# A change to a kernel

A Trainium2 kernel in Tile. Each change is traced through the code before it is run; then its result is given, and at the end why.

## The inputs

From the reference program:

~~~python
kernel_name = 'mk_seq_postln_d1_jaxref_r2_3c4de4'
_drawn_inputs = setup_inputs
def setup_inputs(seed: int=0):
    np.random.seed(seed)
    _w = jnp.asarray
    def _L0_attn_setup():
        import jax, jax.numpy as jnp
        import numpy as np
        B, S, D_IN, D_H = (8, 1024, 512, 512)
        LR = 0.01
        key = jax.random.key(seed)
        ks = jax.random.split(key, 6)
        return {'in_seq': jax.random.normal(ks[0], (B, S, D_IN), jnp.float32), 'theta_K': jax.random.normal(ks[1], (D_H, D_IN), jnp.float32) * 0.02, 'theta_V': jax.random.normal(ks[2], (D_H, D_IN), jnp.float32) * 0.02, 'theta_Q': jax.random.normal(ks[3], (D_H, D_IN), jnp.float32) * 0.02, 'W0': jax.random.normal(ks[4], (D_H, D_H), jnp.float32) * 0.02, 'b0': jnp.zeros((D_H,), jnp.float32)}
    _L0_attn_in = _L0_attn_setup()
    def _L0_ffn_setup():
        import jax, jax.numpy as jnp
        import numpy as np
        E = 8
        K = 2
        key = jax.random.key(seed)
        ks = jax.random.split(key, 8)
        B, T, d = (4, 1024, 512)
        h = 4 * d // E
        s = 0.02
        X = jax.random.normal(ks[0], (B, T, d), jnp.float32)
        routing_W = jax.random.normal(ks[1], (E, d), jnp.float32) * s
        expert_bias = jnp.zeros((E,), jnp.float32)
        sW1 = jax.random.normal(ks[2], (d, h), jnp.float32) * s
        sb1 = jnp.zeros((h,), jnp.float32)
        sW2 = jax.random.normal(ks[3], (h, d), jnp.float32) * s
        sb2 = jnp.zeros((d,), jnp.float32)
        rW1 = jax.random.normal(ks[4], (E, d, h), jnp.float32) * s
        rb1 = jnp.zeros((E, h), jnp.float32)
        rW2 = jax.random.normal(ks[5], (E, h, d), jnp.float32) * s
        rb2 = jnp.zeros((E, d), jnp.float32)
        return dict(X=X, routing_W=routing_W, expert_bias=expert_bias, sW1=sW1, sb1=sb1, sW2=sW2, sb2=sb2, rW1=rW1, rb1=rb1, rW2=rW2, rb2=rb2)
    _L0_ffn_in = _L0_ffn_setup()
    _d = {'L0_attn_in_seq': _L0_attn_in['in_seq'], 'L0_attn_theta_K': _L0_attn_in['theta_K'], 'L0_attn_theta_V': _L0_attn_in['theta_V'], 'L0_attn_theta_Q': _L0_attn_in['theta_Q'], 'L0_attn_W0': _L0_attn_in['W0'], 'L0_attn_b0': _L0_attn_in['b0'], 'L0_ffn_routing_W': _L0_ffn_in['routing_W'], 'L0_ffn_expert_bias': _L0_ffn_in['expert_bias'], 'L0_ffn_sW1': _L0_ffn_in['sW1'], 'L0_ffn_sb1': _L0_ffn_in['sb1'], 'L0_ffn_sW2': _L0_ffn_in['sW2'], 'L0_ffn_sb2': _L0_ffn_in['sb2'], 'L0_ffn_rW1': _L0_ffn_in['rW1'], 'L0_ffn_rb1': _L0_ffn_in['rb1'], 'L0_ffn_rW2': _L0_ffn_in['rW2'], 'L0_ffn_rb2': _L0_ffn_in['rb2']}
    _x0 = _d['L0_attn_in_seq']
    _d['L0_attn_in_seq'] = jax.random.normal(jax.random.fold_in(jax.random.key(seed), 1), (2, 4096, 512), dtype=_x0.dtype)
    del _x0
    return _d
def setup_inputs(seed=0):
    import zlib
    import numpy as np
    out = dict(_drawn_inputs(seed))
    spreads = {'L0_attn_b0': (0.0, 0.1),
     'L0_ffn_expert_bias': (0.0, 0.1),
     'L0_ffn_sb1': (0.0, 0.506),
     'L0_ffn_sb2': (0.0, 0.1),
     'L0_ffn_rb1': (0.0, 0.324),
     'L0_ffn_rb2': (0.0, 0.1)}
    factors = {'L0_attn_theta_K': 3.154, 'L0_attn_theta_V': 3.217}
    for name, (base, spread) in spreads.items():
        noise = np.random.default_rng([zlib.crc32(name.encode()), seed]).standard_normal(out[name].shape)
        drawn = base * np.exp(spread * noise) if base else spread * noise
        out[name] = jnp.asarray(drawn.astype(out[name].dtype))
    for name, factor in factors.items():
        out[name] = (out[name] * factor).astype(out[name].dtype)
    return out
~~~

## The kernel

This version passes the check below.

~~~python
from contextlib import ExitStack
import concourse.bass as bass
import concourse.tile as tile
from concourse import mybir
from concourse.masks import make_identity
from concourse._compat import with_exitstack
F32 = mybir.dt.float32
BF16 = mybir.dt.bfloat16
I32 = mybir.dt.int32
AF = mybir.ActivationFunctionType
ALU = mybir.AluOpType
AX = mybir.AxisListType
P = 128
LR = 0.01
EPS = 1e-5
SB = 32
HB = SB // 2
NB = P // SB
K = 2
GROUPS = (23, 8)
NW = 3
KQ_PACE, X_PACE, C_PACE = 1.0, 0.5, 5.0
PREP, INVERT = 12.0, 95.0
SKIP = 1 << 20
PSUM = bass.MemoryType.PSUM
def interleave(parts):
    live = [[0.0, total, gen] for total, gen in parts]
    while live:
        part = min(live, key=lambda p: p[0] / p[1])
        try:
            part[0] += next(part[2])
        except StopIteration:
            live.remove(part)
def part_of(gen, amount):
    done = 0.0
    while done < amount:
        try:
            n = next(gen)
        except StopIteration:
            return
        done += n
        yield n
def tile_order(n):
    starts = [0]
    for i in range(NW - 1):
        starts.append(starts[-1] + len(range(i, n, NW)))
    return [starts[k % NW] + k // NW for k in range(n)]
@with_exitstack
def postln_block(ctx: ExitStack, tc: tile.TileContext, x, xT, thK, thV, thQ, w0, b0, masks, blk,
                 unit, order, rw, eb, w1s, b1s, w2s, b2s, b2e, wcat, out):
    nc = tc.nc
    B, S, D = x.shape
    NCH = S // P
    DC = D // P
    E = rw.shape[1]
    HF = w1s.shape[1]
    HC = HF // P
    T = B * P
    O2, OB1, OB2 = DC * HF, DC * HF + HC * D, DC * HF + HC * D + HC
    WROW = OB2 + D
    assert sum(GROUPS) == NCH - 1 and wcat.shape[1] == WROW
    BETA = 2.0 * LR / D
    const = ctx.enter_context(tc.tile_pool(name="const", bufs=1))
    xtp = ctx.enter_context(tc.tile_pool(name="xtp", bufs=2))
    xp = ctx.enter_context(tc.tile_pool(name="xp", bufs=3))
    kqp = ctx.enter_context(tc.tile_pool(name="kqp", bufs=2))
    prepp = ctx.enter_context(tc.tile_pool(name="prepp", bufs=2))
    stepp = ctx.enter_context(tc.tile_pool(name="stepp", bufs=2))
    ytp = ctx.enter_context(tc.tile_pool(name="ytp", bufs=1))
    hp = ctx.enter_context(tc.tile_pool(name="hp", bufs=1))
    gp = ctx.enter_context(tc.tile_pool(name="gp", bufs=2))
    cp = ctx.enter_context(tc.tile_pool(name="cp", bufs=2))
    plp = ctx.enter_context(tc.tile_pool(name="plp", bufs=1))
    sm = ctx.enter_context(tc.tile_pool(name="sm", bufs=2))
    invp = ctx.enter_context(tc.tile_pool(name="invp", bufs=1))
    dram = ctx.enter_context(tc.tile_pool(name="dram", bufs=2, space=bass.MemoryType.DRAM))
    ps_p = ctx.enter_context(tc.tile_pool(name="ps_p", bufs=2, space=PSUM))
    ps_s = ctx.enter_context(tc.tile_pool(name="ps_s", bufs=3, space=PSUM))
    ps_f = ctx.enter_context(tc.tile_pool(name="ps_f", bufs=3, space=PSUM))
    xT_t, x_t = {}, {}
    def load_xT(c):
        xT_t[c] = xtp.tile([P, DC, B, P], F32, tag="xT", name=f"xT_{c}")
        nc.sync.dma_start(out=xT_t[c], in_=xT[c])
    def load_x(c):
        x_t[c] = xp.tile([P, B, D], F32, tag="x", name=f"x_{c}")
        nc.sync.dma_start(out=x_t[c],
                          in_=x[:, c * P:(c + 1) * P, :].rearrange("s p d -> p s d"))
    load_xT(0)
    def weight(src, name):
        t = const.tile([P, DC, D], F32, tag=name, name=name)
        nc.sync.dma_start(out=t, in_=src.rearrange("(c p) e -> p c e", p=P))
        return t
    thK_sb = weight(thK, "thK")
    thQ_sb = weight(thQ, "thQ")
    ident = const.tile([P, P], F32, tag="ident", name="ident")
    make_identity(nc, ident)
    ones = const.tile([P, P], F32, tag="ones", name="ones")
    nc.gpsimd.memset(ones, 1.0)
    mask = const.tile([P, 2, P], F32, tag="mask", name="mask")
    nc.sync.dma_start(out=mask, in_=masks)
    blk_sb = const.tile([P, NB], F32, tag="blk", name="blk")
    nc.sync.dma_start(out=blk_sb, in_=blk)
    unit_sb = const.tile([P, 2, SB], F32, tag="unit", name="unit")
    nc.sync.dma_start(out=unit_sb, in_=unit)
    load_xT(1)
    nthV_sb = weight(thV, "thV")
    nc.scalar.mul(nthV_sb, nthV_sb, -1.0)
    W = []
    brep = []
    for s in range(B):
        W.append(weight(w0, f"W{s}"))
        bt = const.tile([P, D], F32, tag=f"brep{s}", name=f"brep{s}")
        nc.sync.dma_start(out=bt, in_=b0.partition_broadcast(P))
        brep.append(bt)
    load_x(0)
    load_x(1)
    rw_sb = const.tile([P, DC, E], F32, tag="rw", name="rw")
    nc.sync.dma_start(out=rw_sb, in_=rw.rearrange("(c p) e -> p c e", p=P))
    eb_sb = const.tile([P, E], F32, tag="eb", name="eb")
    nc.sync.dma_start(out=eb_sb, in_=eb.partition_broadcast(P))
    b1_sb = const.tile([P, HC], F32, tag="b1", name="b1")
    nc.sync.dma_start(out=b1_sb, in_=b1s)
    b2_sb = const.tile([P, D], F32, tag="b2", name="b2")
    nc.sync.dma_start(out=b2_sb, in_=b2s.partition_broadcast(P))
    b1e_sb = const.tile([P, E, HC], F32, tag="b1e", name="b1e")
    nc.sync.dma_start(out=b1e_sb, in_=wcat[:, OB1:OB2].rearrange("(e p) h -> p e h", p=P))
    w1_sb = const.tile([P, DC, HF], F32, tag="w1", name="w1")
    nc.sync.dma_start(out=w1_sb, in_=w1s.rearrange("(c p) h -> p c h", p=P))
    w2_sb = const.tile([P, HC, D], F32, tag="w2", name="w2")
    nc.sync.dma_start(out=w2_sb, in_=w2s.rearrange("(c p) d -> p c d", p=P))
    wbuf = []
    for i in range(NW):
        wbuf.append(const.tile([P, WROW], F32, tag=f"wb{i}", name=f"wb{i}"))
    lower = const.tile([P, E, E], F32, tag="lower", name="lower")
    nc.vector.memset(lower, 0.0)
    for e in range(1, E):
        nc.vector.memset(lower[:, e, 0:e], 1.0)
    def counted(name, n, step, base=0, per_partition=0):
        i = plp.tile([P, n], I32, tag="iota", name=f"i_{name}")
        nc.gpsimd.iota(i, pattern=[[step, n]], base=base, channel_multiplier=per_partition)
        t = const.tile([P, n], F32, tag=name, name=name)
        nc.vector.tensor_copy(t, i)
        return t
    NGM = max(GROUPS)
    NTM = K * B * NGM + E - 1
    row_p = counted("row_p", 1, 0, 0, 1)
    by_time = const.tile([P, len(GROUPS), NTM], F32, tag="by_time", name="by_time")
    nc.sync.dma_start(out=by_time, in_=order[:, 0:NTM].partition_broadcast(P))
    time_p = const.tile([P, len(GROUPS)], F32, tag="time_p", name="time_p")
    nc.sync.dma_start(out=time_p, in_=order[:, 0:P].rearrange("g p -> p g"))
    by_128 = counted("by_128", B * NGM, P)
    code = counted("code", B * NGM, P, 0, 1)
    kk = const.tile([P, K, E], F32, tag="kk", name="kk")
    for k in range(K):
        nc.vector.memset(kk[:, k, :], float(k))
    before = const.tile([P, P], BF16, tag="before", name="before")
    nc.vector.tensor_tensor(before, mask[:, 1, :], ident, ALU.subtract)
    ones16 = const.tile([P, P], BF16, tag="ones16", name="ones16")
    nc.vector.memset(ones16, 1.0)
    class Group:
        def __init__(self, g, c0, n):
            self.g, self.c0, self.n = g, c0, n
            self.rows = n * T
            self.cap = self.rows
            self.tiles = K * self.rows // P + E - 1
            self.order = tile_order(self.tiles)
        def begin(self):
            g = self.g
            def d(tag, shape):
                return dram.tile(shape, F32, tag=f"{tag}{g}", name=f"{tag}{g}", bufs=1)
            self.y, self.base = d("gy", [self.rows, D]), d("gb", [self.rows, D])
            self.table = d("gt", [E * self.cap, 1])
            self.ex = d("ge", [self.tiles * P, D])
            zero = plp.tile([P, E * self.cap // P], F32, tag="big", name=f"zero{g}")
            nc.vector.memset(zero, 0.0)
            nc.sync.dma_start(out=self.table.rearrange("(p n) o -> p (n o)", p=P), in_=zero)
            def t(tag, shape, dt=F32):
                return plp.tile(shape, dt, tag=f"{tag}{g}", name=f"{tag}{g}")
            i = plp.tile([P, E], I32, tag="iota", name=f"i_first{g}")
            nc.gpsimd.iota(i, pattern=[[self.cap, E]], base=0, channel_multiplier=0)
            self.first = t("first", [P, E])
            nc.vector.tensor_copy(self.first, i)
            self.next = t("next", [P, E])
            nc.vector.tensor_copy(self.next, self.first)
            self.cw = t("cw", [P, self.n, B, K])
            self.row = t("row", [P, self.n, B, K])
            self.widx = t("widx", [P, self.tiles], I32)
            self.gidx = t("gidx", [P, self.tiles], I32)
            self.sidx = t("sidx", [P, self.n, B, K], I32)
    groups, of_step = [], {}
    for g, n in enumerate(GROUPS):
        groups.append(Group(g, sum(GROUPS[:g]), n))
        for i in range(n):
            of_step[groups[g].c0 + i] = groups[g]
    def layernorm(t, tag, c, s, scalar=False):
        st = sm.tile([P, 6], F32, tag=tag + "st", name=f"{tag}st_{c}_{s}")
        nc.vector.bn_stats(st, t[:, s, :])
        mv = sm.tile([P, 2], F32, tag=tag + "mv", name=f"{tag}mv_{c}_{s}", bufs=3)
        nc.vector.bn_aggr(mv, st)
        rstd = sm.tile([P, 1], F32, tag=tag + "rs", name=f"{tag}rs_{c}_{s}", bufs=3)
        nc.vector.tensor_scalar(rstd, mv[:, 1:2], EPS, None, ALU.add)
        nc.scalar.activation(rstd, rstd, AF.Sqrt)
        yield
        nc.vector.reciprocal(rstd, rstd)
        if scalar:
            shift = sm.tile([P, 1], F32, tag=tag + "sh", name=f"{tag}sh_{c}_{s}")
            nc.vector.tensor_scalar(shift, mv[:, 0:1], rstd, -1.0, ALU.mult, ALU.mult)
            nc.scalar.activation(t[:, s, :], t[:, s, :], AF.Identity, bias=shift, scale=rstd)
        else:
            nc.vector.tensor_scalar(t[:, s, :], t[:, s, :], mv[:, 0:1], rstd,
                                    ALU.subtract, ALU.mult)
        yield
    prepared = {}
    def prep(c):
        xt = xT_t[c]
        KQ = kqp.tile([P, DC, B, 2, P], F32, tag="kq", name=f"kq_{c}")
        for j, th in enumerate((thK_sb, thQ_sb)):
            for ec in range(0, DC, 2):
                ps = ps_p.tile([P, 2, B, P], F32, tag="pp", name=f"pkq_{c}_{j}_{ec}")
                for i in range(2):
                    for dc in range(DC):
                        nc.tensor.matmul(
                            ps[:, i].rearrange("p s t -> p (s t)"),
                            th[:, dc, (ec + i) * P:(ec + i + 1) * P],
                            xt[:, dc].rearrange("p s t -> p (s t)"),
                            start=(dc == 0), stop=(dc == DC - 1))
                    yield KQ_PACE
                for i in range(2):
                    nc.scalar.copy(KQ[:, ec + i, :, j, :], ps[:, i])
        A1 = prepp.tile([P, B, P], F32, tag="A1", name=f"A1_{c}", bufs=1)
        AQ = prepp.tile([P, B, P], F32, tag="AQ", name=f"AQ_{c}")
        for s in range(B):
            ps = ps_p.tile([P, 2, P], F32, tag="pp", name=f"pa_{c}_{s}")
            for ec in range(DC):
                nc.tensor.matmul(ps.rearrange("p j t -> p (j t)"), KQ[:, ec, s, 0, :],
                                 KQ[:, ec, s].rearrange("p j t -> p (j t)"),
                                 start=(ec == 0), stop=(ec == DC - 1))
            nc.vector.tensor_scalar(A1[:, s, :], ps[:, 0, :], 1.0, -BETA, ALU.add, ALU.mult)
            nc.vector.scalar_tensor_tensor(AQ[:, s, :], ps[:, 1, :], 1.0, mask[:, 1, :],
                                           ALU.add, ALU.mult)
            yield KQ_PACE
        dL = dram.tile([NB, B, SB, SB], F32, tag="dL", name=f"dL_{c}")
        for q in range(NB):
            r = slice(q * SB, (q + 1) * SB)
            nc.sync.dma_start(out=dL[q].rearrange("s i j -> i s j"), in_=A1[r, :, r])
        M = prepp.tile([P, B, P], F32, tag="M", name=f"M_{c}", bufs=1)
        nc.gpsimd.tensor_tensor(M, A1, mask[:, 0:1, :].broadcast_to([P, B, P]), ALU.mult)
        L = invp.tile([P, SB, SB], F32, tag="L", name=f"L_{c}")
        for q in range(NB):
            nc.sync.dma_start(
                out=L[q * SB:(q + 1) * SB].rearrange("p i j -> p (i j)"),
                in_=dL[q].rearrange("s i j -> s (i j)")[None].broadcast_to([HB, B, SB * SB]))
        X = invp.tile([P, 2, SB], F32, tag="X", name=f"X_{c}")
        nc.gpsimd.tensor_copy(X, unit_sb)
        prepared[c] = KQ, AQ, M, L, X
    def invert(c):
        M, L, X = prepared[c][2:]
        for j in range(SB - 1):
            for h in range(2):
                if j >= h * HB:
                    nc.vector.scalar_tensor_tensor(X[:, h, j + 1:], L[:, j + 1:, j],
                                                   X[:, h, j:j + 1], X[:, h, j + 1:],
                                                   ALU.mult, ALU.add)
            if j % 2 == 1 or j >= HB:
                yield X_PACE
        dX = dram.tile([NB, 2, HB * B, SB], F32, tag="dX", name=f"dX_{c}")
        for q in range(NB):
            nc.sync.dma_start(out=dX[q].rearrange("h p i -> p h i"), in_=X[q * SB:(q + 1) * SB])
        CT = invp.tile([P, B, SB], F32, tag="CT", name=f"CT_{c}")
        nc.sync.dma_start(out=CT, in_=dX.rearrange("q h (k s) i -> (q h k) s i", s=B))
        yield C_PACE
        C = invp.tile([P, B, SB], F32, tag="C", name=f"C_{c}")
        nc.vector.transpose(C.rearrange("p s j -> p (s j)"), CT.rearrange("p s j -> p (s j)"))
        DD = []
        for n, t in (("D", C), ("DT", CT)):
            d = prepp.tile([P, B, NB, SB], F32, tag=n, name=f"{n}_{c}", bufs=1)
            nc.vector.tensor_tensor(d, t[:, :, None, :].broadcast_to([P, B, NB, SB]),
                                    blk_sb[:, None, :, None].broadcast_to([P, B, NB, SB]),
                                    ALU.mult)
            DD.append(d.rearrange("p s q j -> p s (q j)"))
        prepared[c] = *prepared[c][:2], M, DD[0], DD[1]
        yield 1.0
    def join(c):
        M, D_, DT = prepared.pop(c)[2:]
        ps = ps_p.tile([P, B, P], F32, tag="pp", name=f"pn_{c}")
        for s in range(B):
            nc.tensor.matmul(ps[:, s, :], M[:, s, :], D_[:, s, :], start=True, stop=True)
        N = prepp.tile([P, B, P], F32, tag="N", name=f"N_{c}", bufs=1)
        nc.scalar.copy(N, ps)
        yield None
        Z = DT
        for l in range(1, NB):
            ps = ps_p.tile([P, B, P], F32, tag="pp", name=f"pz_{c}_{l}")
            for s in range(B):
                nc.tensor.matmul(ps[:, s, :], N[:, s, :], Z[:, s, :], start=True, stop=True)
            Z = prepp.tile([P, B, P], F32, tag="Z", name=f"Z_{c}_{l}", bufs=2)
            nc.vector.tensor_tensor(Z, ps, DT, ALU.add)
            yield Z
    normed = {}
    def step(c):
        KQ, AQ = prepared[c][:2]
        xt, xc = xT_t.pop(c), x_t.pop(c)
        y = xc
        R, F, K, norm = [], [], [], []
        for s in range(B):
            ps = ps_s.tile([P, D], F32, tag="ps", name=f"pr_{c}_{s}")
            for dc in range(DC):
                nc.tensor.matmul(ps, xt[:, dc, s, :], nthV_sb[:, dc, :],
                                 start=(dc == 0), stop=False)
                if dc % 2 == 1:
                    if s > 0:
                        Y = next(levels)
                    yield 2.0
            for ec in range(DC):
                nc.tensor.matmul(ps, KQ[:, ec, s, 0, :], W[s][:, ec, :],
                                 start=False, stop=(ec == DC - 1))
                if ec == 1:
                    if s > 0:
                        Y = next(levels)
                    yield 2.0
            r = stepp.tile([P, D], F32, tag="R", name=f"R_{c}_{s}")
            nc.vector.tensor_tensor(r, ps, brep[s], ALU.add)
            R.append(r)
            nc.gpsimd.tensor_tensor(xc[:, s, :], xc[:, s, :], brep[s], ALU.add)
            if s == 0:
                levels = join(c)
            else:
                Y = next(levels)
            yield 2.5
        for s in range(B):
            ps = ps_s.tile([P, DC, P], F32, tag="ps", name=f"pk_{c}_{s}")
            for ec in range(DC):
                nc.tensor.transpose(ps[:, ec, :], KQ[:, ec, s, 0, :], ident)
            k = stepp.tile([P, DC, P], F32, tag="K", name=f"K_{c}_{s}")
            nc.scalar.copy(k, ps)
            K.append(k)
        yield 2.0
        for s in range(B):
            ps = ps_s.tile([P, D], F32, tag="ps", name=f"pe_{c}_{s}")
            nc.tensor.matmul(ps, Y[:, s, :], R[s], start=True, stop=True)
            f = stepp.tile([P, D], F32, tag="F", name=f"F_{c}_{s}")
            nc.scalar.mul(f, ps, -BETA)
            F.append(f)
            yield 1.0
        for s in range(B):
            ps = ps_s.tile([P, D], F32, tag="ps", name=f"po_{c}_{s}")
            for ec in range(DC):
                nc.tensor.matmul(ps, KQ[:, ec, s, 1, :], W[s][:, ec, :],
                                 start=(ec == 0), stop=False)
                if ec == 1:
                    yield 2.0
            nc.tensor.matmul(ps, AQ[:, s, :], F[s], start=False, stop=True)
            nc.vector.tensor_tensor(y[:, s, :], ps, xc[:, s, :], ALU.add)
            yield 3.0
            for ec in range(DC):
                ps = ps_s.tile([P, D], F32, tag="ps", name=f"pw_{c}_{s}_{ec}")
                nc.tensor.matmul(ps, K[s][:, ec, :], F[s], start=True, stop=True)
                nc.vector.tensor_tensor(W[s][:, ec, :], ps, W[s][:, ec, :], ALU.add)
                yield 1.0
            ps = ps_s.tile([P, D], F32, tag="ps", name=f"pb_{c}_{s}")
            nc.tensor.matmul(ps, ones, F[s], start=True, stop=True)
            nc.vector.tensor_tensor(brep[s], ps, brep[s], ALU.add)
            yield 1.0
            norm.append(layernorm(y, "a", c, s))
            next(norm[s])
            if s == B - 1:
                next(norm[0])
            yield 0.1
        normed[c] = y, norm[B - 1]
    def router(c, yT):
        def small(tag, shape=(P, B, E), bufs=1):
            return sm.tile(list(shape), F32, tag=tag, name=f"{tag}_{c}", bufs=bufs)
        ps = ps_f.tile([P, B, E], F32, tag="pf", name=f"pl_{c}")
        for s in range(B):
            for dc in range(DC):
                nc.tensor.matmul(ps[:, s, :], yT[:, dc, s, :], rw_sb[:, dc, :],
                                 start=(dc == 0), stop=(dc == DC - 1))
        lg = small("lg")
        nc.vector.tensor_tensor(lg, ps, eb_sb[:, None, :].broadcast_to([P, B, E]), ALU.add)
        u = small("u")
        nc.vector.scalar_tensor_tensor(u, lg, -1.0, lg, ALU.mult, ALU.min)
        nc.scalar.activation(u, u, AF.Exp)
        yield
        w = small("w")
        nc.vector.tensor_scalar(w, u, 1.0, None, ALU.add)
        lnw = small("lnw")
        nc.scalar.activation(lnw, w, AF.Ln)
        rank = small("rank")
        full = [P, B, E, E]
        other = lg[:, :, None, :].broadcast_to(full)
        own = lg[:, :, :, None].broadcast_to(full)
        gt = small("gt", full)
        nc.vector.tensor_tensor(gt, other, own, ALU.is_gt)
        eq = small("eq", full)
        nc.vector.tensor_tensor(eq, other, own, ALU.is_equal)
        nc.vector.tensor_tensor(eq, eq, lower[:, None].broadcast_to(full), ALU.mult)
        nc.vector.tensor_tensor(gt, gt, eq, ALU.add)
        nc.vector.tensor_reduce(rank, gt, AX.X, ALU.add)
        yield
        wm = small("wm")
        nc.vector.tensor_scalar(wm, w, -1.0, None, ALU.add)
        z = small("z")
        nc.vector.tensor_scalar(z, wm, 0.0, None, ALU.is_equal)
        nc.vector.tensor_tensor(lnw, lnw, z, ALU.add)
        nc.vector.tensor_tensor(wm, wm, z, ALU.add)
        nc.vector.reciprocal(wm, wm)
        nc.vector.tensor_tensor(lnw, lnw, wm, ALU.mult)
        nc.vector.tensor_tensor(lnw, lnw, u, ALU.mult)
        act = small("act")
        nc.vector.scalar_tensor_tensor(act, lg, 0.0, lnw, ALU.max, ALU.add)
        nc.scalar.activation(act, act, AF.Sqrt)
        if c not in of_step:
            nc.vector.scalar_tensor_tensor(act, rank, K - 0.5, act, ALU.is_lt, ALU.mult)
            yield act
            return
        gr = of_step[c]
        j = c - gr.c0
        chosen = sm.tile([P, B, E], BF16, tag="chosen", name=f"chosen_{c}")
        nc.vector.tensor_scalar(chosen, rank, K - 0.5, None, ALU.is_lt)
        sel = small("sel", (P, B, K, E))
        full = [P, B, K, E]
        nc.vector.tensor_tensor(sel, rank[:, :, None, :].broadcast_to(full),
                                kk[:, None, :, :].broadcast_to(full), ALU.is_equal)
        yield
        ps = ps_f.tile([P, 2, B, E], F32, tag="pf", name=f"pq_{c}")
        for s in range(B):
            nc.tensor.matmul(ps[:, 0, s], before, chosen[:, s], start=True, stop=(s == 0))
            for r in range(s):
                nc.tensor.matmul(ps[:, 0, s], ones16, chosen[:, r], start=False,
                                 stop=(r == s - 1))
        for s in range(B):
            nc.tensor.matmul(ps[:, 1, 0], ones16, chosen[:, s], start=(s == 0),
                             stop=(s == B - 1))
        yield
        place = small("place")
        nc.vector.tensor_tensor(place, ps[:, 0],
                                gr.next[:, None, :].broadcast_to([P, B, E]), ALU.add)
        nc.vector.tensor_tensor(gr.next, ps[:, 1, 0], gr.next, ALU.add)
        for what, to in ((place, gr.row), (act, gr.cw)):
            v = small("selv", (P, B, K, E))
            nc.vector.tensor_tensor(v, sel, what[:, :, None, :].broadcast_to(full), ALU.mult)
            nc.vector.tensor_reduce(to[:, j], v, AX.X, ALU.add)
        ri = sm.tile([P, B, K], I32, tag="ri", name=f"ri_{c}")
        nc.vector.tensor_copy(ri, gr.row[:, j])
        for s in range(B):
            for k in range(K):
                nc.gpsimd.indirect_dma_start(
                    out=gr.table, out_offset=bass.IndirectOffsetOnAxis(ap=ri[:, s, k:k + 1], axis=0),
                    in_=code[:, j * B + s:j * B + s + 1], in_offset=None,
                    bounds_check=E * gr.cap - 1, oob_is_err=False)
    def shared(c):
        gr = of_step.get(c)
        if gr and c == gr.c0:
            gr.begin()
        y, norm = normed.pop(c)
        next(norm)
        yield 1.5
        yT = ytp.tile([P, DC, B, P], F32, tag="yT", name=f"yT_{c}")
        for dc in range(0, DC, 2):
            ps = ps_f.tile([P, 2, B, P], F32, tag="pf", name=f"pt_{c}_{dc}")
            for s in range(B):
                for i in range(2):
                    nc.tensor.transpose(ps[:, i, s, :], y[:, s, (dc + i) * P:(dc + i + 1) * P],
                                        ident)
            nc.scalar.copy(yT[:, dc:dc + 2].rearrange("p i s t -> p (i s t)"),
                           ps.rearrange("p i s t -> p (i s t)"))
        if gr:
            rows = slice((c - gr.c0) * T, (c - gr.c0 + 1) * T)
            nc.sync.dma_start(out=gr.y[rows].rearrange("(s p) d -> p s d", p=P), in_=y)
        yield 1.0
        routing = router(c, yT)
        next(routing)
        yield 1.5
        for s in range(B):
            nc.gpsimd.tensor_tensor(y[:, s, :], y[:, s, :], b2_sb, ALU.add)
        ps = ps_f.tile([P, HC, T], F32, tag="pf", name=f"ph_{c}")
        h = hp.tile([P, HC, B, P], F32, tag="h", name=f"h_{c}")
        for hc in range(HC):
            cf = next(routing)
            for dc in range(DC):
                nc.tensor.matmul(ps[:, hc, :], w1_sb[:, dc, hc * P:(hc + 1) * P],
                                 yT[:, dc].rearrange("p s t -> p (s t)"),
                                 start=(dc == 0), stop=(dc == DC - 1))
            nc.scalar.activation(h[:, hc].rearrange("p s t -> p (s t)"), ps[:, hc, :],
                                 AF.Silu, bias=b1_sb[:, hc:hc + 1])
            yield 2.0
        next(routing, None)
        yield 0.5
        if not gr:
            ps = ps_f.tile([E, B, P], F32, tag="pf", name=f"pct_{c}")
            for s in range(B):
                nc.tensor.transpose(ps[:, s, :], cf[:, s, :], ident)
            cfT = stepp.tile([E, B, P], F32, tag="K", name=f"cfT_{c}")
            nc.scalar.copy(cfT, ps)
            b2e_sb = stepp.tile([E, D], F32, tag="K", name="b2e")
            nc.sync.dma_start(out=b2e_sb, in_=b2e)
            yield 1.0
        for s in range(B):
            ps = ps_f.tile([P, D], F32, tag="pf", name=f"py_{c}_{s}")
            for hc in range(HC):
                nc.tensor.matmul(ps, h[:, hc, s, :], w2_sb[:, hc, :], start=(hc == 0),
                                 stop=(hc == HC - 1 and gr is not None))
            if not gr:
                nc.tensor.matmul(ps, cfT[:, s, :], b2e_sb, start=False, stop=True)
            nc.vector.tensor_tensor(y[:, s, :], ps, y[:, s, :], ALU.add)
            if s == B - 1:
                next(routing, None)
            yield 2.0
        if not gr:
            last.extend((y, yT, cf))
            return
        nc.sync.dma_start(out=gr.base[rows].rearrange("(s p) d -> p s d", p=P), in_=y)
        if c == gr.c0 + gr.n - 1:
            yield from plan(gr)
    last, dense_w = [], []
    def dense_weights(n):
        for _ in range(n):
            e = len(dense_w)
            if e < 2 + 1 + B:
                t = (thK_sb, thQ_sb, nthV_sb, *W)[e].rearrange("p c d -> p (c d)")
            elif e == E - 1:
                t = wbuf[0][:, 0:OB1]
            else:
                t = kqp.tile([P, DC * D], F32, tag="kq", name=f"wd_{e}")
            nc.sync.dma_start(out=t, in_=wcat[e * P:(e + 1) * P, 0:OB1])
            dense_w.append(t)
    def dense(c):
        y, yT, cf = last
        h_e = {}
        for e in range(E + 1):
            if e < E:
                w = dense_w[e]
                h_e[e] = stepp.tile([P, HC, T], F32, tag="F", name=f"hd_{e}")
                for hc in range(HC):
                    ps = ps_f.tile([P, T], F32, tag="pf", name=f"pd_{e}_{hc}")
                    for dc in range(DC):
                        nc.tensor.matmul(ps, w[:, dc * HF + hc * P:dc * HF + (hc + 1) * P],
                                         yT[:, dc].rearrange("p s t -> p (s t)"),
                                         start=(dc == 0), stop=(dc == DC - 1))
                    nc.scalar.activation(h_e[e][:, hc, :], ps, AF.Silu,
                                         bias=b1e_sb[:, e, hc:hc + 1])
                    yield 2.0
            if e > 0:
                w, h = dense_w[e - 1], h_e.pop(e - 1)
                for s in range(B):
                    ps = ps_f.tile([P, D], F32, tag="pf", name=f"pyd_{e}_{s}")
                    for hc in range(HC):
                        nc.tensor.matmul(ps, h[:, hc, s * P:(s + 1) * P],
                                         w[:, O2 + hc * D:O2 + (hc + 1) * D],
                                         start=(hc == 0), stop=(hc == HC - 1))
                    nc.vector.scalar_tensor_tensor(y[:, s, :], ps, cf[:, s, e - 1:e], y[:, s, :],
                                                   ALU.mult, ALU.add)
                    if e == E:
                        for _ in layernorm(y, "d", c, s, scalar=True):
                            pass
                        nc.sync.dma_start(out=out[s, c * P:(c + 1) * P, :], in_=y[:, s, :])
                    yield 2.0
    def plan(gr):
        NT, CAP, g = gr.tiles, gr.cap, gr.g
        def tmp(tag, shape, name=None, dt=F32):
            return plp.tile(shape, dt, tag=tag, name=f"{name or tag}_{g}")
        count = tmp("count", [P, E])
        nc.vector.tensor_tensor(count, gr.next, gr.first, ALU.subtract)
        full = [P, E, CAP // P]
        more = tmp("big", full, "more")
        nc.vector.tensor_tensor(more, by_128[:, None, 0:CAP // P].broadcast_to(full),
                                count[:, :, None].broadcast_to(full), ALU.is_lt)
        tiles = tmp("tiles", [P, E])
        nc.vector.tensor_reduce(tiles, more, AX.X, ALU.add)
        low = tmp("low", [P, E, E])
        nc.vector.tensor_tensor(low, lower, tiles[:, None, :].broadcast_to([P, E, E]), ALU.mult)
        upto = tmp("upto", [P, E])
        nc.vector.tensor_reduce(upto, low, AX.X, ALU.add)
        nc.vector.tensor_tensor(upto, upto, tiles, ALU.add)
        past = tmp("past", [P, E])
        nc.vector.tensor_scalar(past, upto, time_p[:, g:g + 1], None, ALU.is_le)
        r = tmp("r", [P, 2])
        nc.vector.tensor_reduce(r[:, 0:1], past, AX.X, ALU.add)
        nc.vector.tensor_tensor(past, past, tiles, ALU.mult)
        nc.vector.tensor_reduce(r[:, 1:2], past, AX.X, ALU.add)
        nc.vector.scalar_tensor_tensor(r[:, 0:1], r[:, 0:1], float(CAP // P), time_p[:, g:g + 1],
                                       ALU.mult, ALU.add)
        nc.vector.tensor_tensor(r[:, 0:1], r[:, 0:1], r[:, 1:2], ALU.subtract)
        nc.vector.tensor_scalar(r[:, 0:1], r[:, 0:1], float(E * CAP // P - 1), None, ALU.min)
        r32 = tmp("r32", [P, 1], dt=I32)
        nc.vector.tensor_copy(r32, r[:, 0:1])
        codes = tmp("codes", [NT, P])
        nc.gpsimd.indirect_dma_start(
            out=codes, out_offset=None, in_=gr.table.rearrange("(r n) o -> r (n o)", n=P),
            in_offset=bass.IndirectOffsetOnAxis(ap=r32[0:NT, 0:1], axis=0),
            bounds_check=E * CAP // P - 1, oob_is_err=False)
        yield 0.2
        full = [P, NT, E]
        over = tmp("big", full, "over")
        nc.vector.tensor_tensor(over, by_time[:, g, 0:NT, None].broadcast_to(full),
                                upto[:, None, :].broadcast_to(full), ALU.is_ge)
        wr = tmp("wr", [P, NT])
        nc.vector.tensor_reduce(wr, over, AX.X, ALU.add)
        nc.vector.tensor_scalar(wr, wr, float(E - 1), float(P), ALU.min, ALU.mult)
        nc.vector.tensor_scalar(wr, wr, row_p, None, ALU.add)
        has = tmp("has", [P, NT - NW])
        nc.vector.tensor_tensor(has, wr[:, NW:], wr[:, :NT - NW], ALU.is_equal)
        nc.vector.tensor_copy(gr.widx[:, 0:NW], wr[:, 0:NW])
        nc.vector.scalar_tensor_tensor(gr.widx[:, NW:], has, float(SKIP), wr[:, NW:],
                                       ALU.mult, ALU.add)
        step = tmp("step", [P, E - 1])
        nc.vector.tensor_scalar(step, tiles[:, 0:E - 1], float(P), float(-CAP),
                                ALU.mult, ALU.add)
        n = gr.n * B * K
        full = [P, n, E - 1]
        rows = gr.row.rearrange("p n s k -> p (n s k)")
        adj = tmp("big", full, "adj")
        nc.vector.tensor_tensor(adj, rows[:, :, None].broadcast_to(full),
                                gr.first[:, None, 1:].broadcast_to(full), ALU.is_ge)
        nc.vector.tensor_tensor(adj, adj, step[:, None, :].broadcast_to(full), ALU.mult)
        sl = tmp("sl", [P, n])
        nc.vector.tensor_reduce(sl, adj, AX.X, ALU.add)
        nc.vector.tensor_tensor(gr.sidx.rearrange("p n s k -> p (n s k)"), sl, rows, ALU.add)
        yield 8.0
        ps = ps_f.tile([P, NT], F32, tag="pf", name=f"pc_{g}")
        nc.tensor.transpose(ps, codes, ident[0:NT, 0:NT])
        nc.vector.tensor_copy(gr.gidx, ps)
        yield 0.2
    def routed(gr):
        NT = gr.tiles
        g_t, gT, h_t = {}, {}, {}
        def tokens(k):
            g_t[k] = gp.tile([P, D], F32, tag="g", name=f"g_{gr.g}_{k}", bufs=3)
            nc.gpsimd.indirect_dma_start(
                out=g_t[k], out_offset=None, in_=gr.y,
                in_offset=bass.IndirectOffsetOnAxis(ap=gr.gidx[:, k:k + 1], axis=0),
                bounds_check=gr.rows - 1, oob_is_err=False)
        def weights(k):
            nc.gpsimd.indirect_dma_start(
                out=wbuf[k % NW], out_offset=None, in_=wcat,
                in_offset=bass.IndirectOffsetOnAxis(ap=gr.widx[:, k:k + 1], axis=0),
                bounds_check=E * P - 1, oob_is_err=False)
        def turn(k):
            ps = ps_f.tile([P, DC, P], F32, tag="pf", name=f"pg_{gr.g}_{k}")
            t = g_t.pop(k)
            for dc in range(DC):
                nc.tensor.transpose(ps[:, dc, :], t[:, dc * P:(dc + 1) * P], ident)
            gT[k] = gp.tile([P, DC, P], F32, tag="gT", name=f"gT_{gr.g}_{k}")
            nc.scalar.copy(gT[k], ps)
        def hidden(k):
            w, t = wbuf[k % NW], gT.pop(k)
            ps = ps_f.tile([P, HC, P], F32, tag="pf", name=f"phe_{gr.g}_{k}")
            for hc in range(HC):
                for dc in range(DC):
                    nc.tensor.matmul(ps[:, hc, :], w[:, dc * HF + hc * P:dc * HF + (hc + 1) * P],
                                     t[:, dc, :], start=(dc == 0), stop=(dc == DC - 1))
            h_t[k] = gp.tile([P, HC, P], F32, tag="he", name=f"he_{gr.g}_{k}")
            for hc in range(HC):
                nc.scalar.activation(h_t[k][:, hc, :], ps[:, hc, :], AF.Silu,
                                     bias=w[:, OB1 + hc:OB1 + hc + 1])
        def second(k):
            w, h = wbuf[k % NW], h_t.pop(k)
            ps = ps_f.tile([P, D], F32, tag="pf", name=f"pye_{gr.g}_{k}")
            for hc in range(HC):
                nc.tensor.matmul(ps, h[:, hc, :], w[:, O2 + hc * D:O2 + (hc + 1) * D],
                                 start=(hc == 0), stop=(hc == HC - 1))
            o = gp.tile([P, D], F32, tag="o", name=f"o_{gr.g}_{k}")
            nc.vector.tensor_tensor(o, ps, w[:, OB2:OB2 + D], ALU.add)
            v = gr.order[k]
            nc.sync.dma_start(out=gr.ex[v * P:(v + 1) * P], in_=o)
        for k in range(NW):
            tokens(k)
            weights(k)
        yield 4.5
        for k in range(-2, NT):
            if k >= -1 and k + 4 < NT:
                tokens(k + 4)
            if k + 2 < NT:
                turn(k + 2)
                yield 0.5
            if 0 <= k + 1 < NT:
                hidden(k + 1)
                yield 2.0
            if k >= 0:
                second(k)
                if k + NW < NT:
                    weights(k + NW)
                yield 2.0
    def collect(gr):
        got = {}
        def fetch(j):
            c = gr.c0 + j
            acc = cp.tile([P, B, D], F32, tag="acc", name=f"acc_{c}")
            nc.sync.dma_start(out=acc,
                              in_=gr.base[j * T:(j + 1) * T].rearrange("(s p) d -> p s d", p=P))
            z = []
            for s in range(B):
                for k in range(K):
                    t = cp.tile([P, D], F32, tag=f"z{s}{k}", name=f"z_{c}_{s}_{k}")
                    nc.gpsimd.indirect_dma_start(
                        out=t, out_offset=None, in_=gr.ex,
                        in_offset=bass.IndirectOffsetOnAxis(ap=gr.sidx[:, j, s, k:k + 1], axis=0),
                        bounds_check=gr.tiles * P - 1, oob_is_err=False)
                    z.append(t)
            got[j] = acc, z
        fetch(0)
        yield 2.0
        for j in range(gr.n):
            c = gr.c0 + j
            if j + 1 < gr.n:
                fetch(j + 1)
            acc, z = got.pop(j)
            norm = []
            for s in range(B):
                for k in range(K):
                    nc.vector.scalar_tensor_tensor(acc[:, s, :], z[s * K + k],
                                                   gr.cw[:, j, s, k:k + 1], acc[:, s, :],
                                                   ALU.mult, ALU.add)
                    yield 0.8
                norm.append(layernorm(acc, "f", c, s, scalar=True))
                next(norm[s])
                yield 0.4
                if s > 0:
                    next(norm[s - 1])
            next(norm[B - 1])
            nc.sync.dma_start(out=out[:, c * P:(c + 1) * P, :].rearrange("s p d -> p s d"),
                              in_=acc)
    TILE, COLLECT, SHARED, PLAN, DENSE = 4.5, 4.0, 15.0, 10.0, 64.0
    a, b = groups
    tiles = [routed(gr) for gr in groups]
    collects = [collect(gr) for gr in groups]
    spread = range(b.c0 + 1, NCH - 4)
    ahead = prep(1)
    ctx.enter_context(tc.manual_schedule(engines={mybir.EngineType.PE, mybir.EngineType.DVE}))
    interleave([(PREP, prep(0))])
    interleave([(INVERT, invert(0)), (9 * KQ_PACE, part_of(ahead, 9 * KQ_PACE))])
    for c in range(NCH):
        parts = [(43.0, step(c))]
        if c + 1 < NCH:
            parts.append((PREP - 9 * KQ_PACE, ahead) if c == 0 else (PREP, prep(c + 1)))
        if c > 0:
            parts.append((INVERT, invert(c)))
        if c > 0:
            amount = SHARED + (PLAN if c in (b.c0, NCH - 1) else 0.0)
            parts.append((amount * (2 if c == NCH - 1 else 1), shared(c - 1)))
        if c in spread:
            amount = a.tiles * TILE / len(spread) + 1.0
            parts.append((amount, part_of(tiles[0], amount)))
        if c > spread[-1]:
            amount = 5 * COLLECT
            parts.append((amount, part_of(collects[0], amount)))
        interleave(parts)
        if c + 2 < NCH:
            load_xT(c + 2)
            load_x(c + 2)
        if c == NCH - 2:
            dense_weights(2)
    dense_weights(1 + B + 2)
    next(tiles[1])
    interleave([(b.tiles * TILE, tiles[1]), (60.0, shared(NCH - 1)),
                ((a.n - 20) * COLLECT, collects[0])])
    dense_weights(E - len(dense_w))
    interleave([(DENSE, dense(NCH - 1)), (b.n * COLLECT, collects[1])])
def _masks(np):
    i, j = np.arange(P)[:, None], np.arange(P)[None, :]
    mask = np.stack([i // SB < j // SB, i <= j], 1)
    blk = i // SB == np.arange(NB)[None, :]
    k = np.arange(P)[:, None, None] % SB // 2
    unit = np.arange(SB)[None, None, :] == np.array([0, HB])[None, :, None] + k
    return mask.astype(np.float32), blk.astype(np.float32), unit.astype(np.float32)
def kernel(**inputs):
    import numpy as np
    import concourse.bacc as bacc
    from concourse.bass_utils import run_bass_kernel_spmd
    a = {k.removeprefix("L0_"): np.asarray(v) for k, v in inputs.items()}
    x = a["attn_in_seq"]
    B, S, D = x.shape
    H = a["ffn_sW1"].shape[1]
    E = a["ffn_rW1"].shape[0]
    def rows(w):
        return w.reshape(E, w.shape[1] // P, P, w.shape[2]).transpose(0, 2, 1, 3).reshape(E, P, -1)
    wcat = np.concatenate(
        [rows(a["ffn_rW1"]), rows(a["ffn_rW2"]),
         a["ffn_rb1"].reshape(E, H // P, P).transpose(0, 2, 1),
         np.broadcast_to(a["ffn_rb2"][:, None, :], (E, P, D))], 2).reshape(E * P, -1)
    mask, blk, unit = _masks(np)
    tiles = [K * n * B + E - 1 for n in GROUPS]
    order = np.array([tile_order(n) + [0] * (max(max(tiles), P) - n) for n in tiles], np.float32)
    arrays = {
        "x": x,
        "xT": x.reshape(B, S // P, P, D // P, P).transpose(1, 4, 3, 0, 2),
        "thK": a["attn_theta_K"].T,
        "thV": a["attn_theta_V"].T,
        "thQ": a["attn_theta_Q"].T,
        "w0": a["attn_W0"].T,
        "b0": a["attn_b0"],
        "masks": mask,
        "blk": blk,
        "unit": unit,
        "order": order,
        "rw": a["ffn_routing_W"].T,
        "eb": a["ffn_expert_bias"],
        "w1": a["ffn_sW1"],
        "b1": a["ffn_sb1"].reshape(H // P, P).T,
        "w2": a["ffn_sW2"],
        "b2": a["ffn_sb2"],
        "b2e": a["ffn_rb2"],
        "wcat": wcat,
    }
    arrays = {f"{k}_in": np.ascontiguousarray(v) for k, v in arrays.items()}
    nc = bacc.Bacc("TRN2", target_bir_lowering=False, num_devices=1)
    args = [nc.dram_tensor(k, v.shape, mybir.dt.from_np(v.dtype), kind="ExternalInput").ap()
            for k, v in arrays.items()]
    out = nc.dram_tensor("y_out", x.shape, F32, kind="ExternalOutput").ap()
    with tile.TileContext(nc) as tc:
        postln_block(tc, *args, out)
    r = run_bass_kernel_spmd(nc, [arrays], core_ids=[0])
    return r.results[0]["y_out"]
~~~

## The check

Each version is built for the chip and then run in the instruction-level simulator with its race detector on. The run must end, and the outputs must be finite and agree with the reference within bounds. A version can fail by a data race, a semaphore race, a deadlock, NaN or inf, wrong values, a read of memory that it has not written, or a refusal by the build. The simulator fills memory that was never written with NaN and refuses most reads of bytes that still belong to an earlier tile. Tile gives a tile its slot at its first write; tiles of one tag take their slots in the order in which the code first writes them, while other ready work may be reordered; a deadlock over slots is found when the kernel is built. The race detector takes semaphore waits and drains, with what follows from them, as order. Queue order serves between TensorE's matmuls and transposes, except in the row-tile case below; on another engine it does not order a compute instruction's write after an earlier compute instruction's read, whatever the distance. It also counts as data races, when nothing orders them, two engines on one PSUM bank and 32-partition quadrant, reads included; two matmuls from different row tiles of one tiling mode into one bank and quadrant; and two Pool instructions in which different Q7 cores both read or both write the same 16 partitions, the cores being counted from each operand's start partition. A wait on an engine's compute instruction covers its earlier compute instructions. Most reads of SBUF or PSUM bytes last written under another tensor's name are refused, padding included.

## Change 1, to the kernel above

~~~diff
--- before.py
+++ after.py
@@ -144,8 +144,6 @@
     NGM = max(GROUPS)
     NTM = K * B * NGM + E - 1
     row_p = counted("row_p", 1, 0, 0, 1)
-    by_time = const.tile([P, len(GROUPS), NTM], F32, tag="by_time", name="by_time")
-    nc.sync.dma_start(out=by_time, in_=order[:, 0:NTM].partition_broadcast(P))
     time_p = const.tile([P, len(GROUPS)], F32, tag="time_p", name="time_p")
     nc.sync.dma_start(out=time_p, in_=order[:, 0:P].rearrange("g p -> p g"))
     by_128 = counted("by_128", B * NGM, P)
@@ -169,11 +167,12 @@
             def d(tag, shape):
                 return dram.tile(shape, F32, tag=f"{tag}{g}", name=f"{tag}{g}", bufs=1)
             self.y, self.base = d("gy", [self.rows, D]), d("gb", [self.rows, D])
-            self.table = d("gt", [E * self.cap, 1])
+            self.tables = [d(f"gt{i}", [E * self.cap, 1]) for i in range(B * K)]
             self.ex = d("ge", [self.tiles * P, D])
             zero = plp.tile([P, E * self.cap // P], F32, tag="big", name=f"zero{g}")
             nc.vector.memset(zero, 0.0)
-            nc.sync.dma_start(out=self.table.rearrange("(p n) o -> p (n o)", p=P), in_=zero)
+            for table in self.tables:
+                nc.sync.dma_start(out=table.rearrange("(p n) o -> p (n o)", p=P), in_=zero)
             def t(tag, shape, dt=F32):
                 return plp.tile(shape, dt, tag=f"{tag}{g}", name=f"{tag}{g}")
             i = plp.tile([P, E], I32, tag="iota", name=f"i_first{g}")
@@ -243,7 +242,7 @@
         for q in range(NB):
             r = slice(q * SB, (q + 1) * SB)
             nc.sync.dma_start(out=dL[q].rearrange("s i j -> i s j"), in_=A1[r, :, r])
-        M = prepp.tile([P, B, P], F32, tag="M", name=f"M_{c}", bufs=1)
+        M = A1
         nc.gpsimd.tensor_tensor(M, A1, mask[:, 0:1, :].broadcast_to([P, B, P]), ALU.mult)
         L = invp.tile([P, SB, SB], F32, tag="L", name=f"L_{c}")
         for q in range(NB):
@@ -445,7 +444,8 @@
         for s in range(B):
             for k in range(K):
                 nc.gpsimd.indirect_dma_start(
-                    out=gr.table, out_offset=bass.IndirectOffsetOnAxis(ap=ri[:, s, k:k + 1], axis=0),
+                    out=gr.tables[s * K + k],
+                    out_offset=bass.IndirectOffsetOnAxis(ap=ri[:, s, k:k + 1], axis=0),
                     in_=code[:, j * B + s:j * B + s + 1], in_offset=None,
                     bounds_check=E * gr.cap - 1, oob_is_err=False)
     def shared(c):
@@ -543,7 +543,7 @@
             if e > 0:
                 w, h = dense_w[e - 1], h_e.pop(e - 1)
                 for s in range(B):
-                    ps = ps_f.tile([P, D], F32, tag="pf", name=f"pyd_{e}_{s}")
+                    ps = ps_s.tile([P, D], F32, tag="ps", name=f"pyd_{e}_{s}")
                     for hc in range(HC):
                         nc.tensor.matmul(ps, h[:, hc, s * P:(s + 1) * P],
                                          w[:, O2 + hc * D:O2 + (hc + 1) * D],
@@ -559,6 +559,8 @@
         NT, CAP, g = gr.tiles, gr.cap, gr.g
         def tmp(tag, shape, name=None, dt=F32):
             return plp.tile(shape, dt, tag=tag, name=f"{name or tag}_{g}")
+        by_time = tmp("has", [P, NT], "by_time")
+        nc.sync.dma_start(out=by_time, in_=order[g, 0:NT].partition_broadcast(P))
         count = tmp("count", [P, E])
         nc.vector.tensor_tensor(count, gr.next, gr.first, ALU.subtract)
         full = [P, E, CAP // P]
@@ -584,18 +586,24 @@
         nc.vector.tensor_scalar(r[:, 0:1], r[:, 0:1], float(E * CAP // P - 1), None, ALU.min)
         r32 = tmp("r32", [P, 1], dt=I32)
         nc.vector.tensor_copy(r32, r[:, 0:1])
-        codes = tmp("codes", [NT, P])
-        nc.gpsimd.indirect_dma_start(
-            out=codes, out_offset=None, in_=gr.table.rearrange("(r n) o -> r (n o)", n=P),
-            in_offset=bass.IndirectOffsetOnAxis(ap=r32[0:NT, 0:1], axis=0),
-            bounds_check=E * CAP // P - 1, oob_is_err=False)
+        found = []
+        for i, table in enumerate(gr.tables):
+            codes = tmp(f"codes{i}", [NT, P])
+            nc.gpsimd.indirect_dma_start(
+                out=codes, out_offset=None, in_=table.rearrange("(r n) o -> r (n o)", n=P),
+                in_offset=bass.IndirectOffsetOnAxis(ap=r32[0:NT, 0:1], axis=0),
+                bounds_check=E * CAP // P - 1, oob_is_err=False)
+            found.append(codes)
         yield 0.2
-        full = [P, NT, E]
-        over = tmp("big", full, "over")
-        nc.vector.tensor_tensor(over, by_time[:, g, 0:NT, None].broadcast_to(full),
-                                upto[:, None, :].broadcast_to(full), ALU.is_ge)
         wr = tmp("wr", [P, NT])
-        nc.vector.tensor_reduce(wr, over, AX.X, ALU.add)
+        half = (NT + 1) // 2
+        for i in range(0, NT, half):
+            r = slice(i, min(i + half, NT))
+            full = [P, r.stop - r.start, E]
+            over = tmp("big", full, f"over{i}")
+            nc.vector.tensor_tensor(over, by_time[:, r, None].broadcast_to(full),
+                                    upto[:, None, :].broadcast_to(full), ALU.is_ge)
+            nc.vector.tensor_reduce(wr[:, r], over, AX.X, ALU.add)
         nc.vector.tensor_scalar(wr, wr, float(E - 1), float(P), ALU.min, ALU.mult)
         nc.vector.tensor_scalar(wr, wr, row_p, None, ALU.add)
         has = tmp("has", [P, NT - NW])
@@ -618,7 +626,9 @@
         nc.vector.tensor_tensor(gr.sidx.rearrange("p n s k -> p (n s k)"), sl, rows, ALU.add)
         yield 8.0
         ps = ps_f.tile([P, NT], F32, tag="pf", name=f"pc_{g}")
-        nc.tensor.transpose(ps, codes, ident[0:NT, 0:NT])
+        for i, codes in enumerate(found):
+            nc.tensor.matmul(ps, codes, ident[0:NT, 0:NT], start=(i == 0),
+                             stop=(i == B * K - 1))
         nc.vector.tensor_copy(gr.gidx, ps)
         yield 0.2
     def routed(gr):
@@ -640,7 +650,7 @@
             t = g_t.pop(k)
             for dc in range(DC):
                 nc.tensor.transpose(ps[:, dc, :], t[:, dc * P:(dc + 1) * P], ident)
-            gT[k] = gp.tile([P, DC, P], F32, tag="gT", name=f"gT_{gr.g}_{k}")
+            gT[k] = gp.tile([P, DC, P], F32, tag="gT", name=f"gT_{gr.g}_{k}", bufs=1)
             nc.scalar.copy(gT[k], ps)
         def hidden(k):
             w, t = wbuf[k % NW], gT.pop(k)
@@ -649,7 +659,7 @@
                 for dc in range(DC):
                     nc.tensor.matmul(ps[:, hc, :], w[:, dc * HF + hc * P:dc * HF + (hc + 1) * P],
                                      t[:, dc, :], start=(dc == 0), stop=(dc == DC - 1))
-            h_t[k] = gp.tile([P, HC, P], F32, tag="he", name=f"he_{gr.g}_{k}")
+            h_t[k] = gp.tile([P, HC, P], F32, tag="he", name=f"he_{gr.g}_{k}", bufs=1)
             for hc in range(HC):
                 nc.scalar.activation(h_t[k][:, hc, :], ps[:, hc, :], AF.Silu,
                                      bias=w[:, OB1 + hc:OB1 + hc + 1])
@@ -667,25 +677,24 @@
             tokens(k)
             weights(k)
         yield 4.5
-        for k in range(-2, NT):
-            if k >= -1 and k + 4 < NT:
-                tokens(k + 4)
-            if k + 2 < NT:
-                turn(k + 2)
-                yield 0.5
-            if 0 <= k + 1 < NT:
-                hidden(k + 1)
-                yield 2.0
-            if k >= 0:
-                second(k)
-                if k + NW < NT:
-                    weights(k + NW)
-                yield 2.0
+        turn(0)
+        yield 0.5
+        for k in range(NT):
+            if k + NW < NT:
+                tokens(k + NW)
+            hidden(k)
+            if k + 1 < NT:
+                turn(k + 1)
+            yield 2.5
+            second(k)
+            if k + NW < NT:
+                weights(k + NW)
+            yield 2.0
     def collect(gr):
         got = {}
         def fetch(j):
             c = gr.c0 + j
-            acc = cp.tile([P, B, D], F32, tag="acc", name=f"acc_{c}")
+            acc = cp.tile([P, B, D], F32, tag="acc", name=f"acc_{c}", bufs=3)
             nc.sync.dma_start(out=acc,
                               in_=gr.base[j * T:(j + 1) * T].rearrange("(s p) d -> p s d", p=P))
             z = []
@@ -718,8 +727,8 @@
                 if s > 0:
                     next(norm[s - 1])
             next(norm[B - 1])
-            nc.sync.dma_start(out=out[:, c * P:(c + 1) * P, :].rearrange("s p d -> p s d"),
-                              in_=acc)
+            nc.scalar.dma_start(out=out[:, c * P:(c + 1) * P, :].rearrange("s p d -> p s d"),
+                                in_=acc)
     TILE, COLLECT, SHARED, PLAN, DENSE = 4.5, 4.0, 15.0, 10.0, 64.0
     a, b = groups
     tiles = [routed(gr) for gr in groups]
~~~

### Trace

1. Hunks in order, with B=2, S=4096, NCH=32, DC=4, E=8, HC=2:
 - `by_time` leaves const.
 - One table becomes four DRAM tables, tags `gt{i}{g}`, all filled from `zero`.
 - `M = A1` replaces the separate tag "M"; tag "A1" keeps `bufs=1`.
 - The scatter goes to `gr.tables[s * K + k]`.
 - Dense second psum moves from ps_f to ps_s.
 - `by_time` is loaded in plan under tag "has".
 - Four `codes{i}` tiles are gathered; `over` is made in two halves.
 - Four accumulating matmuls replace the transpose.
 - `gT` and `he` drop to one buffer.
 - The `routed` loop is reordered; `acc` gets three buffers; the output DMA moves to the scalar queue.

2. Space, in padded bytes per partition. Changes: by_time -800, M -1024, has +32, codes +1536, big -576 (3168 falls to adj's 2576, padded 2592), gT -2048, he -1024, acc +4096. Net +192. Totals: const 89984, xtp 8192, xp 12288, kqp 16384, prepp 8192, stepp 12288, ytp 4096, hp 2048, gp 13312, cp 28672, invp 4864, sm 2880, plp about 9376. The sum is about 212576. The Trainium skill's SBUF page gives about 208 KiB usable, 212992. It fits by a few hundred bytes. PSUM still takes 2+3+3 banks.

3. Tables. Tags are gt00, gt10, gt20, gt30 for g=0 and gt01 to gt31 for g=1, all distinct. Each table is zeroed before its scatters. Each routed slot is written in exactly one table, so the four gathered values sum to the old code. Group 0 has NT = 92+7 = 99, group 1 has 32+7 = 39, both within 128 partitions. `nc.tensor.matmul(ps, codes, ident[0:NT, 0:NT], ...)` has K=NT, M=128, N=NT, giving [P, NT]. The values are integers up to 5887. One start on i=0 opens a single group in its bank. This closes.

4. `by_time` in tag "has": both `over` halves read it before `has` is first written on DVE. For NT=99, half=50, slices 0:50 and 50:99; for NT=39, 0:20 and 20:39. Every `wr` column is written. The rebinding of `r` to a slice follows the last use of the tile `r`. This closes.

5. `M = A1`, data order. The dL DMAs read A1, then `nc.gpsimd.tensor_tensor(M, A1, ...)` overwrites it in place, element for element. The tile is tracked, so the Pool write waits for the DMAs. The data are right.

6. `M = A1`, lifetime. A1_c is now also read by `nc.tensor.matmul(ps[:, s, :], M[:, s, :], D_[:, s, :], ...)` in join(c). With one buffer, the first write of A1_{c+1} must wait for that matmul. Does some schedule position put the write first? PE and DVE are under `manual_schedule`, so their traced order is kept.

7. The startup, by hand. prep(0) runs whole and leaves A1_0 as M_0. Next comes `interleave([(INVERT, invert(0)), (9 * KQ_PACE, part_of(ahead, 9 * KQ_PACE))])`. invert(0) yields 23 times 0.5, then 5.0, then 1.0, total 17.5 out of 95, so it reaches only ratio 0.18 and ends early. ahead has used two of its nine yields by then. D_0 and DT_0 are therefore traced on DVE before what follows.

8. The nine yields of ahead = prep(1). The KQ section gives 2 th times 2 pairs times 2 = 8. The ninth `next` copies the last pkq_1, then runs s=0 of the A1 loop: matmuls into pa_1_0 (tag "pp"), then W, the DVE `tensor_scalar(A1[:, s, :], ps[:, 0, :], ...)`, the first write of A1_1. Then `scalar_tensor_tensor(AQ...)` also reads pa_1_0. join(0) has not been traced at all: it starts in step(0). W needs the slot of A1_0, which stays held until join(0)'s matmul J. DVE stands at W.

9. Can PE still reach J without W? Loop c=0: `parts = [(43.0, step(c))]` plus `(3, ahead)`. Both start at ratio 0; the tie goes to step(0), which issues two matmuls of pr_0_0 and yields 2.0, ratio 0.047. Then ahead runs at ratio 0: s=1, matmuls into pa_1_1, tag "pp", and its DVE readers queue behind W. Its ratio becomes 0.333, so step(0) goes on to above 14.3. It yields 2, 2, 2.5 more to reach 8.5, then in s=1 at dc=1 it runs `Y = next(levels)`, which traces J, writing pn_0.

10. Slots of ps_p, `bufs=2`. pkq_1's last tile is released by ACT copies, so pa_1_0 and pa_1_1 can hold both slots. pn_0 is the next tile of tag "pp" and needs one of the two. pa_1_0 is released only after W and the AQ operation; pa_1_1 only after DVE operations behind W. Neither can run.

11. The cycle: W waits for the slot of A1_0; A1_0 waits for J; J waits for a "pp" slot; both "pp" slots wait for DVE operations at or behind W. Manual DVE order cannot put W later, and J's PE position is after the matmuls of pa_1_1. Was it open before? Then A1_0's last readers were the dL DMAs and the Pool multiply, neither of which needs join(0), and M_1 was first written on Pool at the end of prep(1), which does not block DVE. The separate M tile was what broke the cycle.

12. Remaining places, briefly. `routed`: gT with one buffer is written by turn(k+1) after hidden(k)'s matmuls, in PE order; he with one buffer is written by hidden(k+1) after second(k). The first tokens and weights trips are 0..2; tokens(k+3) uses g slot k%3, whose turn(k) is already traced. At k=NT-1 neither turn nor tokens is called. `next(tiles[1])` still stops at the 4.5 yield.

13. The dense ps_s tiles come after all steps, so that tag is free. `acc` with three buffers only loosens reuse. `nc.scalar.dma_start` is a plain HWDGE copy, and its wait on acc is tracked. These close.

14. Ranking: the only fault is the slot cycle at the first chunk. It appears whichever way the other engines are ordered. Slot deadlocks are found while building, before any value is computed. The forecast is a deadlock between A1_1's slot and the two ps_p slots.

Verdict before the run: it deadlocks (chance of passing: 3 in 100).

### Result

The version deadlocked.

~~~text
DeadlockException: Deadlock detected!
Tile i_first1_9221 (needed by I-9222, InstIota from kernel.py::179) is waiting for a slot of tag 'iota' of pool 'plp' (bufs=1); all of that tag's slots are held by i_first0_551.
Tile xT_2_523 (needed by I-524, InstDMACopy from kernel.py::83) is waiting for a slot of tag 'xT' of pool 'xtp' (bufs=2); all of that tag's slots are held by xT_0_105, xT_1_124.
Tile x_3_922 (needed by I-923, InstDMACopy from kernel.py::86) is waiting for a slot of tag 'x' of pool 'xp' (bufs=3); all of that tag's slots are held by x_0_137, x_1_139, x_2_525.
Tile X_2_893 (needed by I-894, InstTensorCopy from kernel.py::253) is waiting for a slot of tag 'X' of pool 'invp' (bufs=1); all of that tag's slots are held by X_1_429.
Tile pn_0_399 (needed by I-400, InstMatmult from kernel.py::286) is waiting for a slot of tag 'pp' of pool 'ps_p' (bufs=2); all of that tag's slots are held by pa_1_0_370, pa_1_1_380.
Tile A1_1_368 (needed by I-375, InstTensorScalarPtr from kernel.py::237) is waiting for a slot of tag 'A1' of pool 'prepp' (bufs=1); all of that tag's slots are held by A1_0_235.
If the tiles on a line above must be live at the same time, raise bufs= for their tag or give some of them another tag.
  line 819, in kernel: with tile.TileContext(nc) as tc:
~~~

## Trying a fix

Steps 8 to 11 found it: A1_1_368 waits for A1_0_235, whose reader waits through pn_0_399 for the slots of pa_1_0_370 and pa_1_1_380. A repair must trace join(0) before prep(1) writes A1; a shorter head start does this without a second tile.

~~~diff
--- before.py
+++ after.py
@@ -738,9 +738,9 @@
     ctx.enter_context(tc.manual_schedule(engines={mybir.EngineType.PE, mybir.EngineType.DVE}))
     interleave([(PREP, prep(0))])
-    interleave([(INVERT, invert(0)), (9 * KQ_PACE, part_of(ahead, 9 * KQ_PACE))])
+    interleave([(INVERT, invert(0)), (4 * KQ_PACE, part_of(ahead, 4 * KQ_PACE))])
     for c in range(NCH):
         parts = [(43.0, step(c))]
         if c + 1 < NCH:
-            parts.append((PREP - 9 * KQ_PACE, ahead) if c == 0 else (PREP, prep(c + 1)))
+            parts.append((PREP - 4 * KQ_PACE, ahead) if c == 0 else (PREP, prep(c + 1)))
         if c > 0:
             parts.append((INVERT, invert(c)))
~~~

Four KQ yields remain in loop 0, so A1_1 is written at ratio 4/8, while join(0) starts at 8.5/43 and its last level is traced near 17/43. Later chunks write A1 at 8/12, also after the join. While join(0) runs, at most one pp slot waits for untraced KQ copies. No space is added, so the estimated few hundred bytes of room remain; that total and the untested table sums are the remaining risk. Chance of passing: 88 in 100.

The patched version passed the check.

The run confirms that the version builds and computes right values; it was not run on a chip. The patch removes the slot cycle and shortens the head start of `prep(1)` from nine `KQ_PACE` units to four. "must trace join(0) before" is too strong: a second A1 buffer would break the cycle too, space permitting. "its last level is traced near 17/43" is false: that `next` runs at 14.5/43. No run tested a hunk alone.

## Why change 1 failed

The deciding rule comes from the code and the message: under `manual_schedule`, a tile's first write that waits for a slot must not stand in a fixed engine order where the last use of the tile holding that slot needs, directly or through other waits, this write or something behind it. Before the change the separate M protected these lines: A1_0's last readers were the dL DMAs and the Pool multiply, none of which needs `join(0)`.

On a chip. The build stops while the instructions are being ordered, so no program exists and nothing reaches a chip.

The trace in hindsight. The forecast of a slot deadlock held. Steps 8 to 11 decided it, and they hold. Step 2's total comes to 212544 bytes when plp is summed to 9344, against "about 9376", still under about 208 KiB. The patched version shows that this fits, and that the four tables, the "has" reuse and the reordered `routed` together give values within bounds in the simulator. No second fault was named.

To carry over. When a tile of a one-buffer tag is made to live on under a new name, find its new last reader, and check that this reader needs nothing that stands at or behind the first write of the next tile in a fixed engine order, prefetched pieces and pacing ratios included. Tracing the reader before that write is one way to ensure this, if neither the reader nor what it needs waits for a slot whose release is that write or stands behind it. Count also whether the reader's own PSUM slot can be held by tiles whose release is that write or stands behind it.
